# A change to a kernel

A Trainium2 kernel in Tile for eight cores. Each change is traced through the code before it is run; then its result is given, and at the end why.

## The reference

~~~python
import numpy as np
import jax
import jax.numpy as jnp
def _softmax(x, axis=-1):
    return jax.nn.softmax(x, axis=axis)
def _gelu(x):
    return jax.nn.gelu(x, approximate=True)
def _silu(x):
    return jax.nn.silu(x)
def _sigmoid(x):
    return jax.nn.sigmoid(x)
def _layernorm(x, axis=-1, eps=1e-05):
    m = jnp.mean(x, axis=axis, keepdims=True)
    v = jnp.var(x, axis=axis, keepdims=True)
    return (x - m) / jnp.sqrt(v + eps)
def _scatter_add(tgt, idx, src, axis=0):
    return tgt.at[idx].add(src)
def _segment_sum(src, seg, n):
    return jax.ops.segment_sum(src, seg, n)
kernel_name = 'mk_seq_postln_d1_jaxref_r8_d03870'
def setup_float32(seed: int=0):
    np.random.seed(seed)
    _w = jnp.asarray
    def _L0_attn_setup():
        import jax, jax.numpy as jnp
        import numpy as np
        import math
        D_MODEL = 128
        NUM_HEADS = 16
        HEAD = D_MODEL // NUM_HEADS
        EPS = 1e-05
        def _layernorm(x, w, b):
            mean = jnp.mean(x, axis=-1, keepdims=True)
            var = jnp.var(x, axis=-1, keepdims=True)
            return (x - mean) * w / jnp.sqrt(var + EPS) + b
        key = jax.random.key(0)
        ks = jax.random.split(key, 5)
        x = jax.random.normal(ks[0], (2, 256, D_MODEL), dtype=jnp.float32)
        wq = jax.random.uniform(ks[1], (NUM_HEADS, D_MODEL, HEAD), dtype=jnp.float32) * 0.02
        wk = jax.random.uniform(ks[2], (NUM_HEADS, D_MODEL, HEAD), dtype=jnp.float32) * 0.02
        wv = jax.random.uniform(ks[3], (NUM_HEADS, D_MODEL, HEAD), dtype=jnp.float32) * 0.02
        wo = jax.random.uniform(ks[4], (D_MODEL, D_MODEL), dtype=jnp.float32) * 0.02
        ln_w = jnp.ones((D_MODEL,), dtype=jnp.float32)
        ln_b = jnp.zeros((D_MODEL,), dtype=jnp.float32)
        return {'x': x, 'ln_w': ln_w, 'ln_b': ln_b, 'wq': wq, 'wk': wk, 'wv': wv, 'wo': wo}
    _L0_attn_in = _L0_attn_setup()
    def _L0_ffn_setup():
        import jax, jax.numpy as jnp
        import numpy as np
        ALPHA = 1.0
        key = jax.random.key(0)
        ks = jax.random.split(key, 7)
        B, S, IN, OUT = (8, 1024, 128, 128)
        RANK, DDIM, UDIM = (4, 100, 50)
        return {'hidden_states': jax.random.normal(ks[0], (B, S, IN), dtype=jnp.float32), 'W': jax.random.normal(ks[1], (OUT, IN), dtype=jnp.float32) * 0.02, 'b': jax.random.normal(ks[2], (OUT,), dtype=jnp.float32) * 0.02, 'lora_down': jax.random.normal(ks[3], (RANK, DDIM), dtype=jnp.float32) * 0.1, 'lora_up': jax.random.normal(ks[4], (UDIM, RANK), dtype=jnp.float32) * 0.1, 'down_aux': jax.random.normal(ks[5], (DDIM, IN), dtype=jnp.float32) * 0.03, 'up_aux': jax.random.normal(ks[6], (OUT, UDIM), dtype=jnp.float32) * 0.03}
    _L0_ffn_in = _L0_ffn_setup()
    _d = {'L0_attn_x': _L0_attn_in['x'], 'L0_attn_ln_w': _L0_attn_in['ln_w'], 'L0_attn_ln_b': _L0_attn_in['ln_b'], 'L0_attn_wq': _L0_attn_in['wq'], 'L0_attn_wk': _L0_attn_in['wk'], 'L0_attn_wv': _L0_attn_in['wv'], 'L0_attn_wo': _L0_attn_in['wo'], 'L0_ffn_W': _L0_ffn_in['W'], 'L0_ffn_b': _L0_ffn_in['b'], 'L0_ffn_lora_down': _L0_ffn_in['lora_down'], 'L0_ffn_lora_up': _L0_ffn_in['lora_up'], 'L0_ffn_down_aux': _L0_ffn_in['down_aux'], 'L0_ffn_up_aux': _L0_ffn_in['up_aux']}
    _x0 = _d['L0_attn_x']
    _d['L0_attn_x'] = jax.random.normal(jax.random.fold_in(jax.random.key(0), 1), (32, 256, 128), dtype=_x0.dtype)
    del _x0
    return _d
def reference_float32(L0_attn_x, L0_attn_ln_w, L0_attn_ln_b, L0_attn_wq, L0_attn_wk, L0_attn_wv, L0_attn_wo, L0_ffn_W, L0_ffn_b, L0_ffn_lora_down, L0_ffn_lora_up, L0_ffn_down_aux, L0_ffn_up_aux):
    def _L0_attn_ref(x, ln_w, ln_b, wq, wk, wv, wo):
        import jax, jax.numpy as jnp
        import numpy as np
        import math
        D_MODEL = 128
        NUM_HEADS = 16
        HEAD = D_MODEL // NUM_HEADS
        EPS = 1e-05
        def _layernorm(x, w, b):
            mean = jnp.mean(x, axis=-1, keepdims=True)
            var = jnp.var(x, axis=-1, keepdims=True)
            return (x - mean) * w / jnp.sqrt(var + EPS) + b
        y = _layernorm(x, ln_w, ln_b)
        seq_len = y.shape[-2]
        q = jnp.einsum('bsd,hde->bhse', y, wq)
        k = jnp.einsum('bsd,hde->bhse', y, wk)
        v = jnp.einsum('bsd,hde->bhse', y, wv)
        scores = jnp.einsum('bhse,bhte->bhst', q, k) / math.sqrt(HEAD)
        causal = jnp.triu(jnp.full((seq_len, seq_len), -jnp.inf, dtype=scores.dtype), k=1)
        scores = scores + causal
        weights = jax.nn.softmax(scores, axis=-1)
        attn = jnp.einsum('bhst,bhte->bshe', weights, v)
        attn = attn.reshape(*attn.shape[:-2], -1)
        out = attn @ wo
        return out + x
    def _L0_ffn_ref(hidden_states, W, b, lora_down, lora_up, down_aux, up_aux):
        import jax, jax.numpy as jnp
        import numpy as np
        ALPHA = 1.0
        lilora_weight = up_aux @ (lora_up @ (lora_down @ down_aux))
        base = jnp.einsum('bsi,oi->bso', hidden_states, W) + b
        delta = jnp.einsum('bsi,oi->bso', hidden_states, lilora_weight)
        return base + ALPHA * delta
    x = L0_attn_x
    x = _layernorm(x + _L0_attn_ref(x, L0_attn_ln_w, L0_attn_ln_b, L0_attn_wq, L0_attn_wk, L0_attn_wv, L0_attn_wo), axis=-1)
    x = _layernorm(x + _L0_ffn_ref(x, L0_ffn_W, L0_ffn_b, L0_ffn_lora_down, L0_ffn_lora_up, L0_ffn_down_aux, L0_ffn_up_aux), axis=-1)
    return x
_drawn_inputs = setup_float32
def setup_float32(seed=0):
    import zlib
    import numpy as np
    out = dict(_drawn_inputs(seed))
    spreads = {'L0_attn_ln_w': (1.0, 0.6), 'L0_attn_ln_b': (0.0, 0.8)}
    factors = {'L0_attn_wq': 8.0,
     'L0_attn_wk': 8.0,
     'L0_attn_wv': 8.0,
     'L0_attn_wo': 8.0,
     'L0_ffn_b': 8.553,
     'L0_ffn_lora_down': 3.965,
     'L0_ffn_lora_up': 4.372,
     'L0_ffn_down_aux': 3.672,
     'L0_ffn_up_aux': 4.074}
    for name, (base, spread) in spreads.items():
        noise = np.random.default_rng([zlib.crc32(name.encode()), seed]).standard_normal(out[name].shape)
        drawn = base * np.exp(spread * noise) if base else spread * noise
        out[name] = jnp.asarray(drawn.astype(out[name].dtype))
    for name, factor in factors.items():
        out[name] = (out[name] * factor).astype(out[name].dtype)
    return out
def setup_inputs():
    return {k: jnp.asarray(v).astype(jnp.bfloat16) for k, v in setup_float32(0).items()}
def reference(**inputs):
    out = reference_float32(**{k: v.astype(jnp.float32) for k, v in inputs.items()})
    return jax.tree.map(lambda v: v.astype(jnp.bfloat16), out)
~~~

## The kernel

This version passes the check below.

~~~python
import concourse.bass as bass
import concourse.tile as tile
from concourse import mybir
from concourse.libnrt import PhysicalAddress, logical_to_physical_core_id
from concourse.replica_groups import get_dma_mask_from_physical
F32 = mybir.dt.float32
BF16 = mybir.dt.bfloat16
AF = mybir.ActivationFunctionType
ALU = mybir.AluOpType
ENG = mybir.EngineType
P = 128
NB = 4
S = 256
D = 128
H = 16
E = 8
EPS = 1e-5
PAIRS = (False, True, True, False)
GROUPS = [list(range(8))]
REC_MIN, REC_MAX = 1e-33, 1e30
SHIFT = -40.0
def input_shard_spec():
    return {}
def _route(arm):
    rank = arm.logical % 8
    root = logical_to_physical_core_id(arm.logical - rank, arm.node_id_4)
    pa = PhysicalAddress.from_phys(root, node_id=arm.node_id_4)
    mask = None if rank == 0 else get_dma_mask_from_physical(int(arm) % 128, root)
    return rank, pa, mask
ORDER = """
ident kz1 va2 ident2 cmat warm0 va0 hmj kz0 va1 warm1 va3 hm warm3 kz2 warm4 warm8 kz3 x0 a00st warm2 a01st r00ln
warm6 r00ex lnw lnwf wq wqs qzz2 xh00 r01ln warm7 r01ex xh01 warm5 wk wks lnb lnbf tpx01 qzz3 x1 a1st tpx00 warm9
warm10 xT00 r1ln xT01 wv r1ex mq00 mk00 warm11 nm1 q00 x2 k0v0_0 warm12 xh1 k0v2_0 z0 mq01 mv00 k0v1_0 x3 mk01 mv01
k0v3_0 warm13 q01 k0v2_1 wo z1 sc000 k0v3_1 k0v1_1 vaug00 a2st k0v0_1 warm14 pt000 tpx1 sc001 xT1 a3st mq1 pt001 mk1
pm000 sc010 k1 ffw vaug01@DVE r2ln kv1_1 q1 sc011 r2ex bbc pt010 nm2 nm3 pm001 kv0_1 xh2@DVE mv1 ff0 av000 vaug1
kv2_1 pt011 tpx2 sc012 ff1 pm010 kv3_1 z1h1 ff2 av001 xT2 pt012 xh3 sc013 ff3 z1h0 mq2 av010 pm011 pt013 q2 sc100
woc pm012 z1_2 mk2 ff4 pt100 sc101 z2_2 pm013 ff5 av012 z3_2 k2 pt101 av011 pm100 sc110 kv0_2 tpx3 av013 kv1_2 pt110
xT3 sc111 pm101 onw0 z0_2 mq3 mk3 pt111 mv2 sc112 kv2_2 q3 pm110 k3 tpw0 kv3_2 av100 pt112 oTw0 sc113 pm111 vaug2
kv2_3 zw0 pt113 av101 kv1_3 pm112 bw0st sc200 kv0_3 av111 zbw0 pt200 av110 pm113 z0_3 sc210 z2_3 av112 rbw0ln pt210
av113 pm200 sc201 z1_3 onw1 tp2w0 z3_3 rbw0ex pt201 sc211 zTw0 pm210 kv3_3 tpw1 mv3 uw0 pt211 oTw1 sc212 pm201 yw0
zw1 cw0st pt212 av200 sc213 pm211 vaug3 av210 rcw0ln bw1st pt213 av201 pm212 sc300 zbw1 av211 rcw0ex rbw1ln av212
pm213 pt300 yow0 tp2w1 sc310 zTw1 sndw0 av213 rbw1ex pt310 uw1 pm300 sc301 onw2 yw1 pt301 tpw2 pm310 sc311 oTw2
cw1st zw2 storew0 pt311 pm301 sc312 zbw2 av300 bw2st pt312 tp2w2 sc313 pm311 zTw2 av301 rbw2ln uw2 rcw1ln pm312 onw3
rbw2ex pt313 yw2 tpw3 av312 av310 oTw3 rcw1ex cw2st pm313 zw3 yow1@ACT av311 zbw3 rcw2ln av313 bw3st sndw1 rcw2ex
tp2w3 zTw3@ACT onw4 rbw3ln uw3 rbw3ex yow2@ACT tpw4 yw3 oTw4 cw3st zw4 sndw2 zbw4 rcw3ln bw4st rcw3ex tp2w4 storew1
zTw4@ACT yow3 rbw4ln flag1 uw4 rbw4ex sndw3 flag0 yw4 sndf cw4st storew2 rcw4ln rcw4ex yow4 sndw4 storew3 storew4
"""
class Plan:
    def __init__(self, pools):
        self.ops, self.writer, self.pools = [], {}, pools
    def op(self, name, eng, dur, fn, reads=(), writes=(), b=0, use=(), alloc=None, at=0, extra=0, bank=None, alt=None):
        o = dict(name=name, i=len(self.ops), eng=eng, dur=dur, fn=fn, b=b, at=at, extra=extra, alloc=alloc,
                 use=list(use) + ([alloc[1]] if alloc else []), reads=list(reads), writes=list(writes) + [name])
        o["bank"] = o["use"] if bank is None else [bank]
        o["alt"] = alt
        self.ops.append(o)
    def emit(self):
        by = {o["name"]: o for o in self.ops}
        for n in ORDER.split():
            n, _, other = n.partition("@")
            (by[n]["alt"][2] if other else by[n]["fn"])()
def exact(tc, nc, x_d, out, cp, scp, opp, msp, c):
    V, A, G, PE_ = nc.vector, nc.scalar, nc.gpsimd, nc.tensor
    AX = mybir.AxisListType.X
    def ct(shape, name, dt=BF16):
        return cp.tile(shape, dt, name="e_" + name)
    def ms(shape=(P, 512), dt=F32):
        return msp.tile(list(shape), dt, name="ms")
    def stats(src, mv, rs, st):
        for t in range(2):
            V.bn_stats(out=st[:, t, :], in_=src[:, t, :])
        for t in range(2):
            V.bn_aggr(out=mv[:, t, :], in_=st[:, t, :])
        V.tensor_scalar(out=rs[:], in0=mv[:, :, 1], scalar1=EPS, scalar2=None, op0=ALU.add)
        A.activation(out=rs[:], in_=rs[:], func=AF.Ln)
        A.activation(out=rs[:], in_=rs[:], func=AF.Exp, scale=-0.5)
    cm = ct([P, 2, S], "cm", F32)
    G.memset(cm[:], 0.0)
    G.affine_select(out=cm[:], in_=cm[:], pattern=[[P, 2], [-1, S]], compare_op=ALU.is_ge, fill=-3.0e38, base=0,
                    channel_multiplier=1)
    x, xh, xT = ct([P, 2, D], "x"), ct([P, 2, D], "xh"), ct([P, S], "xT")
    q, k = ct([P, S], "q"), ct([P, S], "k")
    mv, rs, st = ct([P, 2, 2], "mv", F32), ct([P, 2], "rs", F32), ct([P, 2, 6], "st", F32)
    mv1, rs1 = ct([P, 2, 2], "mv1", F32), ct([P, 2], "rs1", F32)
    sm, pr, pT = ct([P, 4, S], "sm", F32), ct([P, 4, S], "pr"), ct([P, 8, P], "pT")
    mx, rec = ct([P, 4, 1], "mx", F32), ct([P, 4, 1], "rec", F32)
    on, oT = ct([P, 2, H, E], "on"), ct([P, S], "oT")
    zb, zT, y, yo = ct([P, 2, D], "zb"), ct([P, 2, P], "zT"), ct([P, 2, D], "y", F32), ct([P, 2, D], "yo")
    kv, z, vaug = c["kv"], c["z"], c["vaug"]
    NBATCH = x_d.shape[0]
    with tc.For_i(0, NBATCH, 1) as b:
        nc.sync.dma_start(out=x[:], in_=x_d[bass.ds(b, 1)].rearrange("o (t p) d -> p (o t) d", p=P))
        stats(x, mv, rs, st)
        for t in range(2):
            V.tensor_scalar(out=xh[:, t, :], in0=x[:, t, :], scalar1=mv[:, t, 0:1], scalar2=rs[:, t:t + 1],
                            op0=ALU.subtract, op1=ALU.mult)
        tp = ms([P, 2, P], BF16)
        for t in range(2):
            PE_.transpose(tp[:, t, :], xh[:, t, :], c["ident"][:])
        V.tensor_scalar(out=xT[:], in0=tp[:].rearrange("p t s -> p (t s)"), scalar1=c["lnf"][:, 0:1],
                        scalar2=c["lnf"][:, 1:2], op0=ALU.mult, op1=ALU.add)
        qk = ms()
        PE_.matmul(qk[:, 0:S], lhsT=c["wqs"][:], rhs=xT[:], start=True, stop=True)
        PE_.matmul(qk[:, S:2 * S], lhsT=c["wks"][:], rhs=xT[:], start=True, stop=True)
        V.tensor_copy(out=q[:], in_=qk[:, 0:S])
        V.tensor_copy(out=k[:], in_=qk[:, S:2 * S])
        for j in range(4):
            r = slice(32 * j, 32 * j + 32)
            V.tensor_copy(out=kv[r, j, :], in_=k[r, :])
        for t in range(2):
            hs = slice(t * P, t * P + P)
            V.tensor_tensor(out=z[:, :, hs], in0=q[:, hs].unsqueeze(1).broadcast_to((P, 4, P)), in1=c["hm"][:],
                            op=ALU.mult)
        vp = ms()
        for t in range(2):
            PE_.matmul(vp[:, t * P:(t + 1) * P], lhsT=xT[:, t * P:(t + 1) * P], rhs=c["wvs"], start=True, stop=True)
        V.tensor_copy(out=vaug[:, :, :, 0:E], in_=vp[:, 0:S].rearrange("p (t h e) -> p t h e", t=2, h=H))
        for t in range(2):
            with tc.For_i(0, 4, 1) as j:
                sc = scp.tile([P, 2, 512], F32, name="sc")
                s4 = sc[:].rearrange("p a (b t) -> p (a b) t", b=2)
                for g in range(4):
                    PE_.matmul(s4[:, g, :], lhsT=z[:, g, t * P:(t + 1) * P],
                               rhs=kv[:, bass.ds(j, 1), :].rearrange("p o t -> p (o t)"), start=True, stop=True)
                V.tensor_tensor(out=sm[:], in0=s4, in1=cm[:, t:t + 1, :].broadcast_to((P, 4, S)), op=ALU.add)
                V.tensor_reduce(out=mx[:], in_=sm[:], axis=AX, op=ALU.max)
                V.tensor_tensor(out=sm[:], in0=sm[:], in1=mx[:].broadcast_to((P, 4, S)), op=ALU.subtract)
                A.activation(out=pr[:], in_=sm[:], func=AF.Exp)
                pp = ms([P, 8, P], BF16)
                for g in range(4):
                    for u in range(2):
                        PE_.transpose(pp[:, 2 * g + u, :], pr[:, g, u * P:(u + 1) * P], c["ident"][:])
                V.tensor_copy(out=pT[:], in_=pp[:])
                o = opp.tile([P, 4, E + 1], F32, name="o")
                for g in range(4):
                    for u in range(2):
                        PE_.matmul(o[:, g, :], lhsT=pT[:, 2 * g + u, :],
                                   rhs=vaug[:, u, bass.ds(4 * j + g, 1), :].rearrange("p o e -> p (o e)"),
                                   start=u == 0, stop=u == 1)
                V.reciprocal(out=rec[:], in_=o[:, :, E:E + 1])
                V.tensor_tensor(out=on[:, t, bass.ds(4 * j, 4), :], in0=o[:, :, 0:E],
                                in1=rec[:].broadcast_to((P, 4, E)), op=ALU.mult)
        tp = ms([P, 2, P], BF16)
        for t in range(2):
            PE_.transpose(tp[:, t, :], on[:, t, :, :].rearrange("p h e -> p (h e)"), c["ident"][:])
        V.tensor_copy(out=oT[:], in_=tp[:].rearrange("p t s -> p (t s)"))
        zp = ms([P, 2, D])
        for t in range(2):
            PE_.matmul(zp[:, t, :], lhsT=c["ident2"][:], rhs=x[:, t, :], start=True, stop=False)
            PE_.matmul(zp[:, t, :], lhsT=oT[:, t * P:(t + 1) * P], rhs=c["woc"][:], start=False, stop=True)
        V.scalar_tensor_tensor(out=zb[:], in0=mv[:, :, 0:1].broadcast_to((P, 2, D)), scalar=-2.0, in1=zp[:],
                               op0=ALU.mult, op1=ALU.add)
        stats(zp, mv1, rs1, st)
        tp = ms([P, 2, P], BF16)
        for t in range(2):
            PE_.transpose(tp[:, t, :], zb[:, t, :], c["ident"][:])
        V.tensor_copy(out=zT[:], in_=tp[:])
        up = ms([P, 2, D])
        for t in range(2):
            PE_.matmul(up[:, t, :], lhsT=zT[:, t, :], rhs=c["weT"][:], start=True, stop=True)
        for t in range(2):
            V.scalar_tensor_tensor(out=y[:, t, :], in0=up[:, t, :], scalar=rs1[:, t:t + 1], in1=c["bc"][:],
                                   op0=ALU.mult, op1=ALU.add)
        stats(y, mv1, rs1, st)
        V.tensor_tensor(out=yo[:], in0=y[:], in1=rs1[:].unsqueeze(2).broadcast_to((P, 2, D)), op=ALU.mult)
        nc.sync.dma_start(out=out[bass.ds(b, 1)].rearrange("o (t p) d -> p (o t) d", p=P), in_=yo[:])
def kernel(tc, ins, outs):
    nc = tc.nc
    out = outs[0]
    x_d = ins["L0_attn_x"]
    V, A, G, PE_ = nc.vector, nc.scalar, nc.gpsimd, nc.tensor
    with (
        tc.tile_pool(name="const", bufs=1) as cp,
        tc.psum_pool(name="sc", bufs=2) as scp,
        tc.psum_pool(name="op", bufs=1) as opp,
        tc.psum_pool(name="ms", bufs=3) as msp,
    ):
        def ct(shape, name, dt=BF16):
            return cp.tile(shape, dt, name=name)
        xs = ct([P, NB, 2, D], "xs")
        def load_x(*bs):
            for arm in tc.SwitchCoreId([ENG.SP], n=256):
                r0 = (arm.logical % 8) * NB
                for b in bs:
                    nc.sync.dma_start(out=xs[:, b], in_=x_d[r0 + b].rearrange(
                        "(p t) d -> p t d" if PAIRS[b] else "(t p) d -> p t d", t=2))
        def load_w(eng, n, t):
            eng.dma_start(out=t[:], in_=ins["L0_attn_" + n].rearrange("h d e -> d h e"))
        w3 = {n: ct([P, H, E], n) for n in ("wq", "wk", "wv")}
        lnw, lnb = ct([P, 1], "lnw"), ct([P, 1], "lnb")
        wo, W, ua = ct([P, D], "wo"), ct([P, D], "W"), ct([P, 50], "ua")
        da, ldT, luT = ct([100, D], "da"), ct([100, 4], "ldT"), ct([4, 50], "luT")
        bcol = ct([P, 1], "bcol")
        col = lambda a: a.rearrange("(p o) -> p o", o=1)
        with tc.manual_schedule(engines={ENG.SP, ENG.Activation}):
            load_x(0)
            A.preload_act_table_set("natural_log_exp_and_others")
            load_w(A, "wq", w3["wq"])
            nc.sync.dma_start(out=lnw[:], in_=col(ins["L0_attn_ln_w"]))
            load_w(nc.sync, "wk", w3["wk"])
            nc.sync.dma_start(out=lnb[:], in_=col(ins["L0_attn_ln_b"]))
            load_x(1)
            load_w(nc.sync, "wv", w3["wv"])
            load_x(2, 3)
            nc.sync.dma_start(out=wo[:], in_=ins["L0_attn_wo"][:, :])
            nc.sync.dma_start(out=da[:], in_=ins["L0_ffn_down_aux"][:, :])
            nc.sync.dma_start(out=ldT[:], in_=ins["L0_ffn_lora_down"].rearrange("r k -> k r"))
            nc.sync.dma_start(out=luT[:], in_=ins["L0_ffn_lora_up"].rearrange("u r -> r u"))
            nc.sync.dma_start(out=ua[:], in_=ins["L0_ffn_up_aux"][:, :])
            nc.sync.dma_start(out=W[:], in_=ins["L0_ffn_W"][:, :])
            nc.sync.dma_start(out=bcol[:], in_=col(ins["L0_ffn_b"]))
        pl = Plan({"sc": 2, "o": 1, "ms": 3})
        op = pl.op
        T = {}
        def ms(key, shape=(P, 512), dt=F32):
            T[key] = msp.tile(list(shape), dt, name="ms")
            return T[key]
        for n, t in (("x0", 2520), ("wq", 3420), ("lnw", 3400), ("wk", 4400), ("lnb", 4450), ("x1", 4600), ("wv", 5600),
                     ("x2", 6000), ("x3", 6400), ("wo", 6700), ("ffw", 9000)):
            op(n, "X" + n, 0, lambda: None, at=t)
        ones, ident, ident2 = ct([P, P], "ones"), ct([P, P], "ident"), ct([P, P], "ident2")
        hm = ct([P, 4, P], "hm")
        hmj = ct([P, 4], "hmj", F32)
        qz = [ct([P, 4, S], f"qz{b}") for b in range(NB)]
        kvt = [ct([P, 4, S], f"kv{b}") for b in range(NB)]
        vaug = [ct([P, 2, H, E + 1], f"vaug{b}") for b in range(NB)]
        def c_ident():
            G.memset(ones[:], 1.0)
            G.affine_select(out=ident[:], in_=ones[:], pattern=[[1, P]], compare_op=ALU.is_equal,
                            fill=0.0, base=0, channel_multiplier=-1)
        op("ident", "POOL", 400, c_ident)
        op("hmj", "DVE", 200, lambda: V.tensor_reduce(out=hmj[:], in_=ident[:].rearrange("p (a g) -> p g a", g=4),
                                                      axis=mybir.AxisListType.X, op=ALU.add), reads=["ident"])
        op("hm", "DVE", 330, lambda: V.tensor_copy(out=hm[:], in_=hmj[:].unsqueeze(2).broadcast_to((P, 4, P))),
           reads=["hmj"])
        op("ident2", "DVE", 100, lambda: V.tensor_scalar(out=ident2[:], in0=ident[:], scalar1=2.0, scalar2=None,
                                                         op0=ALU.mult), reads=["ident"], b=1)
        for b in range(NB):
            e, eng, d = (V, "DVE", 541) if b < 2 else (G, "POOL", 881)
            op(f"kz{b}", eng, d, lambda b=b, e=e: e.memset(kvt[b][:], 0.0), b=b)
            if b > 1:
                op(f"qzz{b}", "POOL", 881, lambda b=b: G.memset(qz[b][:], 0.0), b=b)
            op(f"va{b}", "POOL", 300, lambda b=b: G.memset(vaug[b][:], 1.0), b=b)
        def warm(i):
            if i == 0:
                T["warm"] = opp.tile([P, 512], F32, name="o")
            PE_.matmul(T["warm"][:], lhsT=kvt[1][:, 0, 0:P], rhs=kvt[1][:, 0:2, :], start=True, stop=True)
        for i in range(15):
            op(f"warm{i}", "PE", 427 if i < 9 else 220, lambda i=i: warm(i), alloc=("o", "warm") if i == 0 else None,
               reads=["kz1"] if i == 0 else ["warm0"], use=["warm"], at=0 if i < 9 else 4700 + 450 * (i - 9))
        def rstd(nm, rs, reads, writes, b):
            op(nm + "ln", "ACT", 95, lambda: A.activation(out=rs, in_=rs, func=AF.Ln), reads=reads, b=b)
            op(nm + "ex", "ACT", 95, lambda: A.activation(out=rs, in_=rs, func=AF.Exp, scale=-0.5), reads=[nm + "ln"],
               writes=writes, b=b)
        def stats(nm, n, src, mv, rs, reads, use, b):
            st = ct([P, n, 6], f"st{nm}", F32)
            def f():
                for t in range(n):
                    V.bn_stats(out=st[:, t, :], in_=src(t))
                for t in range(n):
                    V.bn_aggr(out=mv[:, t, :], in_=st[:, t, :])
                V.tensor_scalar(out=rs, in0=mv[:, :, 1], scalar1=EPS, scalar2=None, op0=ALU.add)
            op(nm + "st", "DVE", 273 * n + 175, f, reads=reads, use=use, b=b)
        mv0 = ct([P, NB, 2, 2], "mv0", F32)
        rs0 = ct([P, NB, 2], "rs0", F32)
        for t in range(2):
            stats(f"a0{t}", 1, lambda _, t=t: xs[:, 0, t, :], mv0[:, 0, t:t + 1], rs0[:, 0, t:t + 1], ["x0"], (), 0)
            rstd(f"r0{t}", rs0[:, 0, t:t + 1], [f"a0{t}st"], [f"rs00{t}"], 0)
        for b in range(1, NB):
            stats(f"a{b}", 2, lambda t, b=b: xs[:, b, t, :], mv0[:, b], rs0[:, b], [f"x{b}"], (), b)
        for lo, hi in ((1, 2), (2, 4)):
            rstd(f"r{lo}", rs0[:, lo:hi], [f"a{b}st" for b in range(lo, hi)], [f"rs0{b}" for b in range(lo, hi)], lo)
        perm = lambda w: w.rearrange("d (j g) e -> d j e g", g=4)
        view = lambda t: t[:].rearrange("d (j e g) -> d j e g", j=4, g=4)
        wqs, wks, wvs = ct([P, P], "wqs"), ct([P, P], "wks"), w3["wv"][:].rearrange("p h e -> p (h e)")
        sc8 = 1.0 / (8.0 ** 0.5)
        lnf = ct([P, 2], "lnf", F32)
        op("lnwf", "POOL", 100, lambda: G.tensor_copy(out=lnf[:, 0:1], in_=lnw[:]), reads=["lnw"])
        op("lnbf", "POOL", 100, lambda: G.tensor_copy(out=lnf[:, 1:2], in_=lnb[:]), reads=["lnb"])
        op("wqs", "ACT", 200, lambda: A.mul(out=view(wqs), in_=perm(w3["wq"][:]), mul=sc8), reads=["wq"],
           alt=("DVE", 196, lambda: V.tensor_scalar(out=view(wqs), in0=perm(w3["wq"][:]), scalar1=sc8, scalar2=None,
                                                    op0=ALU.mult)))
        op("wks", "ACT", 200, lambda: A.copy(out=view(wks), in_=perm(w3["wk"][:])), reads=["wk"],
           alt=("DVE", 196, lambda: V.tensor_copy(out=view(wks), in_=perm(w3["wk"][:]))))
        cst, cmv = ct([P, 6], "cst", F32), ct([P, 2], "cmv", F32)
        woc, weT, bc = ct([P, D], "woc"), ct([P, D], "weT"), ct([P, D], "bc", F32)
        cmat, bbc = ct([P, P], "cmat"), ct([P, P], "bbc")
        op("cmat", "DVE", 100, lambda: V.tensor_scalar(out=cmat[:], in0=ident[:], scalar1=-1.0 / D, scalar2=None,
                                                       op0=ALU.add), reads=["ident"], b=1)
        op("bbc", "POOL", 250, lambda: G.tensor_copy(out=bbc[:], in_=bcol[:].broadcast_to((P, P))), reads=["ffw"], b=1)
        def f_woc():
            V.bn_stats(out=cst[:], in_=wo[:])
            V.bn_aggr(out=cmv[:], in_=cst[:])
            V.tensor_scalar(out=woc[:], in0=wo[:], scalar1=cmv[:, 0:1], scalar2=None, op0=ALU.subtract)
        op("woc", "DVE", 540, f_woc, reads=["wo"], b=1)
        a_sb, b_sb, uaT = ct([4, D], "a_sb"), ct([50, D], "b_sb"), ct([50, D], "uaT")
        def ff(i, e=None):
            cp = A.copy if e == "ACT" else V.tensor_copy
            if i == 0:
                ps = ms("ff")
                PE_.matmul(ps[0:4, 0:128], lhsT=ldT[:], rhs=da[:], start=True, stop=True)
                PE_.matmul(ps[0:50, 256:384], lhsT=ua[:], rhs=cmat[:], start=True, stop=True)
                return
            ps = T["ff"]
            if i == 1:
                cp(out=a_sb[:], in_=ps[0:4, 0:128])
                cp(out=uaT[:], in_=ps[0:50, 256:384])
            if i == 2:
                PE_.matmul(ps[0:50, 128:256], lhsT=luT[:], rhs=a_sb[:], start=True, stop=True)
            if i == 3:
                cp(out=b_sb[:], in_=ps[0:50, 128:256])
            if i == 4:
                PE_.matmul(ps[:, 384:512], lhsT=b_sb[:], rhs=uaT[:], start=True, stop=False)
                PE_.matmul(ps[:, 384:512], lhsT=W[:], rhs=cmat[:], start=False, stop=False)
                PE_.matmul(ps[:, 384:512], lhsT=ident[:], rhs=cmat[:], start=False, stop=True)
                PE_.matmul(ps[:, 0:128], lhsT=bbc[:], rhs=cmat[:], start=True, stop=True)
            if i == 5:
                cp(out=weT[:], in_=ps[:, 384:512])
                cp(out=bc[:], in_=ps[:, 0:128])
        for i, (e, d) in enumerate((("PE", 210), ("DVE", 400), ("PE", 110), ("DVE", 200), ("PE", 300), ("DVE", 400))):
            op(f"ff{i}", e, d, lambda i=i: ff(i), b=1,
               reads=["ffw", "ident", "cmat"] if i == 0 else [f"ff{i - 1}"] + ["bbc"] * (i == 4),
               alloc=("ms", "ff") if i == 0 else None, use=["ff"],
               alt=("ACT", d * 0.8, lambda i=i: ff(i, "ACT")) if e == "DVE" else None)
        def front0():
            xh, xT, q = ct([P, 2, D], "xh0"), ct([P, S], "xT0"), ct([P, S], "q0")
            kv, z = kvt[0], qz[0]
            for t in range(2):
                K = lambda n, t=t: f"{n}0{t}"
                ts = slice(t * P, t * P + P)
                op(K("xh"), "DVE", 223, lambda t=t: V.tensor_scalar(
                    out=xh[:, t, :], in0=xs[:, 0, t, :], scalar1=mv0[:, 0, t, 0:1], scalar2=rs0[:, 0, t:t + 1],
                    op0=ALU.subtract, op1=ALU.mult), reads=[K("rs0")])
                op(K("tpx"), "PE", 66, lambda t=t, K=K: PE_.transpose(ms(K("tpx"), [P, P], BF16)[:], xh[:, t, :], ident[:]),
                   reads=[K("xh"), "ident"], alloc=("ms", K("tpx")))
                op(K("xT"), "DVE", 255, lambda ts=ts, K=K: V.tensor_scalar(
                    out=xT[:, ts], in0=T[K("tpx")][:], scalar1=lnf[:, 0:1], scalar2=lnf[:, 1:2], op0=ALU.mult, op1=ALU.add),
                   reads=[K("tpx"), "lnwf", "lnbf"], use=[K("tpx")])
                def mq(ts=ts, K=K):
                    T[K("qk")] = scp.tile([P, 2, 512], F32, name="sc")
                    PE_.matmul(T[K("qk")][:, 0, 0:P], lhsT=wqs[:], rhs=xT[:, ts], start=True, stop=True)
                op(K("mq"), "PE", 66, mq, reads=[K("xT"), "wqs"], alloc=("sc", K("qk")), bank=K("bkq"))
                op(K("mk"), "PE", 66, lambda ts=ts, K=K: PE_.matmul(T[K("qk")][:, 1, 0:P], lhsT=wks[:], rhs=xT[:, ts],
                                                                  start=True, stop=True),
                   reads=[K("xT"), "wks", K("mq")], use=[K("qk")], bank=K("bkk"))
                op(K("mv"), "PE", 66, lambda ts=ts, K=K: PE_.matmul(ms(K("vp"))[:, 0:P], lhsT=xT[:, ts], rhs=wvs,
                                                                  start=True, stop=True),
                   reads=[K("xT"), "wv"], alloc=("ms", K("vp")))
                op(K("vaug"), "ACT", 158, lambda t=t, K=K: A.copy(
                    out=vaug[0][:, t, :, 0:E], in_=T[K("vp")][:, 0:P].rearrange("p (h e) -> p h e", h=H)),
                   reads=[K("mv"), "va0"], use=[K("vp")],
                   alt=("DVE", 198, lambda t=t, K=K: V.tensor_copy(
                       out=vaug[0][:, t, :, 0:E], in_=T[K("vp")][:, 0:P].rearrange("p (h e) -> p h e", h=H))))
                for j in range(4):
                    r = slice(32 * j, 32 * j + 32)
                    op(f"k0v{j}_{t}", "ACT", 158, lambda j=j, r=r, ts=ts, K=K: A.copy(out=kv[r, j, ts],
                                                                                  in_=T[K("qk")][r, 1, 0:P]),
                       reads=[K("mk"), "kz0"], use=[K("qk")], bank=K("bkk"))
                op(K("q"), "DVE", 198, lambda ts=ts, K=K: V.tensor_copy(out=q[:, ts], in_=T[K("qk")][:, 0, 0:P]),
                   reads=[K("mq")], use=[K("qk")], bank=K("bkq"))
                op(f"z{t}", "DVE", 335, lambda ts=ts: V.tensor_tensor(
                    out=z[:, :, ts], in0=q[:, ts].unsqueeze(1).broadcast_to((P, 4, P)), in1=hm[:], op=ALU.mult),
                   reads=[K("q"), "hm"])
        def front(b):
            xh, xT = ct([P, 2, D], f"xh{b}"), ct([P, S], f"xT{b}")
            q, k, kv, z = ct([P, S], f"q{b}"), ct([P, S], f"k{b}"), kvt[b], qz[b]
            nm = ct([P, 2], f"nm{b}", F32)
            K = lambda n: f"{n}{b}"
            xTv = xT[:].rearrange("f (p t) -> f t p", t=2) if PAIRS[b] else xT[:].rearrange("f (t p) -> f t p", t=2)
            def xhat():
                for t in range(2):
                    G.tensor_scalar(out=xh[:, t, :], in0=xs[:, b, t, :], scalar1=rs0[:, b, t:t + 1],
                                    scalar2=nm[:, t:t + 1], op0=ALU.mult, op1=ALU.add)
            op(K("nm"), "DVE", 75, lambda: V.scalar_tensor_tensor(
                out=nm[:], in0=mv0[:, b, :, 0], scalar=-1.0, in1=rs0[:, b], op0=ALU.mult, op1=ALU.mult),
               reads=[K("rs0")], b=b)
            def xhat_v():
                for t in range(2):
                    V.tensor_scalar(out=xh[:, t, :], in0=xs[:, b, t, :], scalar1=rs0[:, b, t:t + 1],
                                    scalar2=nm[:, t:t + 1], op0=ALU.mult, op1=ALU.add)
            op(K("xh"), "POOL", 842, xhat, reads=[K("nm")], b=b, alt=("DVE", 446, xhat_v))
            def tr():
                tp = ms(K("tpx"), [P, 2, P], BF16)
                for t in range(2):
                    PE_.transpose(tp[:, t, :], xh[:, t, :], ident[:])
            op(K("tpx"), "PE", 131, tr, reads=[K("xh"), "ident"], alloc=("ms", K("tpx")), b=b)
            op(K("xT"), "DVE", 330, lambda: V.tensor_scalar(
                out=xTv, in0=T[K("tpx")][:], scalar1=lnf[:, 0:1], scalar2=lnf[:, 1:2], op0=ALU.mult, op1=ALU.add),
               reads=[K("tpx"), "lnwf", "lnbf"], use=[K("tpx")], b=b)
            def proj(lo, w):
                def f():
                    qk = ms(K("qk")) if lo == 0 else T[K("qk")]
                    PE_.matmul(qk[:, lo:lo + S], lhsT=w[:], rhs=xT[:], start=True, stop=True)
                return f
            def mvv():
                vp = ms(K("vp"))
                for t in range(2):
                    PE_.matmul(vp[:, t * P:(t + 1) * P], lhsT=xT[:, t * P:(t + 1) * P], rhs=wvs,
                               start=True, stop=True)
            op(K("mq"), "PE", 131, proj(0, wqs), reads=[K("xT"), "wqs"], alloc=("ms", K("qk")), b=b)
            op(K("mk"), "PE", 131, proj(S, wks), reads=[K("xT"), "wks", K("mq")], use=[K("qk")], b=b)
            op(K("mv"), "PE", 131, mvv, reads=[K("xT"), "wv"], alloc=("ms", K("vp")), b=b)
            vdst = vaug[b][:, :, :, 0:E]
            vsrc = lambda: T[K("vp")][:, 0:S].rearrange("p (t h e) -> p t h e", t=2, h=H)
            ksrc = lambda: T[K("qk")][:, S:2 * S]
            qsrc = lambda: T[K("qk")][:, 0:S]
            op(K("vaug"), "DVE", 331, lambda: V.tensor_copy(out=vdst, in_=vsrc()), reads=[K("mv"), K("va")],
               use=[K("vp")], b=b, alt=("ACT", 264, lambda: A.copy(out=vdst, in_=vsrc())))
            op(K("k"), "DVE", 331, lambda: V.tensor_copy(out=k[:], in_=ksrc()), reads=[K("mk")], use=[K("qk")], b=b,
               alt=("ACT", 264, lambda: A.copy(out=k[:], in_=ksrc())))
            op(K("q"), "DVE", 331, lambda: V.tensor_copy(out=q[:], in_=qsrc()), reads=[K("mq")], use=[K("qk")], b=b,
               alt=("ACT", 264, lambda: A.copy(out=q[:], in_=qsrc())))
            for j in range(4):
                r = slice(32 * j, 32 * j + 32)
                op(K(f"kv{j}_"), "SP", 560, lambda j=j, r=r: nc.sync.dma_start(out=kv[r, j, :], in_=k[r, :]),
                   reads=[K("k"), K("kz")], extra=1700, b=b)
            if b == 1:
                for h in range(2):
                    hs = slice(h * P, h * P + P)
                    op(f"z1h{h}", "DVE", 335, lambda hs=hs: V.tensor_tensor(
                        out=z[:, :, hs], in0=q[:, hs].unsqueeze(1).broadcast_to((P, 4, P)), in1=hm[:], op=ALU.mult),
                       reads=[K("q"), "hm"], b=b)
            else:
                for g in range(4):
                    op(K(f"z{g}_"), "SP", 560, lambda g=g: nc.sync.dma_start(out=z[g::4, g, :], in_=q[g::4, :]),
                       reads=[K("q"), K("qzz")], extra=1700, b=b)
        def unit(b, h, i):
            U = lambda n: f"{n}{b}{h}{i}"
            pt = ct([P, 2, 4, P], U("pt"))
            def scores():
                sc = T[U("sc")] = scp.tile([P, 2, 512], F32, name="sc")
                for c in range(2):
                    j, t = (2 * i + c, 0) if h == 0 else (i, c)
                    PE_.matmul(sc[:, c, :], lhsT=kvt[b][:, j, t * P:(t + 1) * P],
                               rhs=qz[b][:, :, h * P:(h + 1) * P], start=True, stop=True)
            if b == 0:
                need = [f"z{h}"] + ([f"k0v{2 * i}_0", f"k0v{2 * i + 1}_0"] if h == 0 else [f"k0v{i}_0", f"k0v{i}_1"])
            else:
                need = ([f"z1h{h}"] if b == 1 else [f"z{g}_{b}" for g in range(4)]) + ([f"kv{2 * i}_{b}", f"kv{2 * i + 1}_{b}"] if h == 0 else [f"kv{i}_{b}"])
            op(U("sc"), "PE", 530, scores, reads=need, alloc=("sc", U("sc")), b=b)
            op(U("pt"), "ACT", 904, lambda: A.activation(out=pt[:].rearrange("p c g s -> p c (g s)"), in_=T[U("sc")][:],
                                                         func=AF.Exp, bias=SHIFT), reads=[U("sc")], use=[U("sc")], b=b)
            def mask():
                dg = pt[:] if h == 0 else pt[:, 1]
                G.affine_select(out=dg, in_=dg, pattern=[[0, 2], [0, 4], [1, P]][h:], compare_op=ALU.is_ge,
                                fill=0.0, base=0, channel_multiplier=-1)
            op(U("pm"), "POOL", 579 if h else 1033, mask, reads=[U("pt")], b=b)
            def av():
                o = T[f"o{b}"]
                for g in range(4):
                    for c in range(2):
                        if h == 0:
                            hd = 4 * (2 * i + c) + g
                            PE_.matmul(o[:, 0, hd, :], lhsT=pt[:, c, g, :], rhs=vaug[b][:, 0, hd, :],
                                       start=True, stop=True)
                        else:
                            hd = 4 * i + g
                            PE_.matmul(o[:, 1, hd, :], lhsT=pt[:, c, g, :], rhs=vaug[b][:, c, hd, :],
                                       start=c == 0, stop=c == 1)
            def av0():
                T[f"o{b}"] = opp.tile([P, 2, H, E + 1], F32, name="o")
                av()
            first = h == 0 and i == 0
            op(U("av"), "PE", 225, av0 if first else av, reads=[U("pm")] + ([f"vaug{b}"] if b else ["vaug00", "vaug01"][:h + 1]) + ([] if first else [f"av{b}00"]),
               alloc=("o", f"o{b}") if first else None, use=[f"o{b}"], b=b)
        recs = ct([P, NB, 2, H, 1], "recs", F32)
        flag = ct([P, 2], "flag", F32)
        flags = ct([P, 8, 2], "flags", F32)
        fmm = ct([P, 2], "fmm", F32)
        waves = [(b, (0, 1)) for b in range(NB - 1)] + [(NB - 1, (0,)), (NB - 1, (1,))]
        got = [ct([P, 8, len(ts) * D], f"got{w}") for w, (b, ts) in enumerate(waves)]
        yos = [ct([P, len(ts), D], f"yo{w}") for w, (b, ts) in enumerate(waves)]
        def back(w, cc):
            b, ts = waves[w]
            n, t0 = len(ts), ts[0]
            K = lambda s: f"{s}w{w}"
            rec = recs[:, b, t0:t0 + n]
            on, oT = ct([P, n, H, E], K("on")), ct([P, n * P], K("oT"))
            zb, zT = ct([P, n, D], K("zb")), ct([P, n, P], K("zT"))
            mv, rs = ct([P, n, 2], K("mv"), F32), ct([P, n], K("rs"), F32)
            mv2, rs2 = ct([P, n, 2], K("mv2"), F32), ct([P, n], K("rs2"), F32)
            y, yo = ct([P, n, D], K("y"), F32), yos[w]
            def norm():
                o = T[f"o{b}"]
                V.reciprocal(out=rec, in_=o[:, t0:t0 + n, :, E:E + 1])
                V.tensor_tensor(out=on[:], in0=o[:, t0:t0 + n, :, 0:E], in1=rec.broadcast_to((P, n, H, E)), op=ALU.mult)
            op(K("on"), "DVE", 250 + 200 * n, norm, use=[f"o{b}"], b=b,
               reads=[f"av{b}{t}{i}" for t in ts for i in range(2 + 2 * t)])
            def tr1():
                tp = ms(K("tp"), [P, n, P], BF16)
                for t in range(n):
                    PE_.transpose(tp[:, t, :], on[:, t, :, :].rearrange("p h e -> p (h e)"), ident[:])
            op(K("tp"), "PE", 66 * n, tr1, reads=[K("on")], alloc=("ms", K("tp")), b=b)
            osrc = lambda: T[K("tp")][:].rearrange("p t s -> p (t s)")
            op(K("oT"), "DVE", 66 + 66 * n, lambda: V.tensor_copy(out=oT[:], in_=osrc()), reads=[K("tp")],
               use=[K("tp")], b=b, alt=("ACT", 51 + 107 * n, lambda: A.copy(out=oT[:], in_=osrc())))
            def mm_o():
                z = ms(K("z"), [P, n, P])
                for t in range(n):
                    PE_.matmul(z[:, t, :], lhsT=ident2[:], rhs=xs[:, b, ts[t], :], start=True, stop=False)
                    lt = oT[:].rearrange("f (p t) -> f t p", t=n)[:, t, :] if PAIRS[b] else oT[:, t * P:(t + 1) * P]
                    PE_.matmul(z[:, t, :], lhsT=lt, rhs=woc[:], start=False, stop=True)
            op(K("z"), "PE", 135 * n, mm_o, reads=[K("oT"), "ident2", "woc"], alloc=("ms", K("z")), b=b)
            op(K("zb"), "DVE", 65 + 135 * n, lambda: V.scalar_tensor_tensor(
                out=zb[:], in0=mv0[:, b, t0:t0 + n, 0:1].broadcast_to((P, n, D)), scalar=-2.0, in1=T[K("z")][:],
                op0=ALU.mult, op1=ALU.add), reads=[K("z")], use=[K("z")], b=b)
            stats(K("b"), n, lambda t: T[K("z")][:, t, :], mv, rs[:], [K("z")], [K("z")], b)
            rstd(K("rb"), rs[:], [K("b") + "st"], [K("rsb")], b)
            def tr2():
                tp2 = ms(K("tp2"), [P, n, P], BF16)
                for t in range(n):
                    PE_.transpose(tp2[:, t, :], zb[:, t, :], ident[:])
            op(K("tp2"), "PE", 66 * n, tr2, reads=[K("zb")], alloc=("ms", K("tp2")), b=b)
            op(K("zT"), "DVE", 66 + 66 * n, lambda: V.tensor_copy(out=zT[:], in_=T[K("tp2")][:]),
               reads=[K("tp2")], use=[K("tp2")], b=b,
               alt=("ACT", 51 + 107 * n, lambda: A.copy(out=zT[:], in_=T[K("tp2")][:])))
            def mm_f():
                u = ms(K("u"), [P, n, P])
                for j in range(n):
                    PE_.matmul(u[:, j, :], lhsT=zT[:, j, :], rhs=weT[:], start=True, stop=True)
            op(K("u"), "PE", 66 * n, mm_f, reads=[K("zT"), "ff5"], alloc=("ms", K("u")), b=b)
            def yf():
                for j in range(n):
                    V.scalar_tensor_tensor(out=y[:, j, :], in0=T[K("u")][:, j, :], scalar=rs[:, j:j + 1], in1=bc[:],
                                           op0=ALU.mult, op1=ALU.add)
            op(K("y"), "DVE", 263 * n, yf, reads=[K("u"), K("rsb")], use=[K("u")], b=b)
            stats(K("c"), n, lambda t: y[:, t, :], mv2, rs2[:], [K("y")], (), b)
            rstd(K("rc"), rs2[:], [K("c") + "st"], [K("rsc")], b)
            def fin():
                if n == 1:
                    V.tensor_scalar(out=yo[:, 0, :], in0=y[:, 0, :], scalar1=rs2[:, 0:1], scalar2=None, op0=ALU.mult)
                else:
                    V.tensor_tensor(out=yo[:], in0=y[:], in1=rs2[:].unsqueeze(2).broadcast_to((P, n, D)), op=ALU.mult)
            def fin_a():
                for j in range(n):
                    A.activation(out=yo[:, j, :], in_=y[:, j, :], func=AF.Copy, scale=rs2[:, j:j + 1])
            op(K("yo"), "DVE", 58 + 138 * n, fin, reads=[K("rsc")], b=b, alt=("ACT", 293 * n, fin_a))
            def send():
                for arm in tc.SwitchCoreId([ENG.Pool], n=256):
                    rank, pa, rmask = _route(arm)
                    if rank == 0:
                        cc.wait_entry_barrier(synchronizes=[got[w][:]])
                    else:
                        cc.remote_dma(got[w][:, rank, :], yo[:].rearrange("p j o -> p (j o)"),
                                      remote_sem=cc.sems[w], pid=pa.pnc, routing_id=pa.rid, dma_engine_mask=rmask)
            op(K("snd"), "POOL", 400, send, reads=[K("yo")], b=b, extra=1900)
            op(K("store"), "XDQ", 1456 if PAIRS[b] else 1456 * n, lambda: None, reads=[K("snd")], b=b)
        def f_flag(i):
            V.tensor_reduce(out=flag[:, i:i + 1], in_=recs[:].rearrange("p b t h o -> p (b t h o)"),
                            axis=mybir.AxisListType.X, op=(ALU.max, ALU.min)[i])
        for i in range(2):
            op(f"flag{i}", "DVE", 200, lambda i=i: f_flag(i), reads=[f"onw{w}" for w in range(len(waves))], b=NB - 1)
        def send_flag(cc):
            for arm in tc.SwitchCoreId([ENG.Pool], n=256):
                rank, pa, rmask = _route(arm)
                if rank == 0:
                    cc.wait_entry_barrier(synchronizes=[flags[:]])
                else:
                    cc.remote_dma(flags[:, rank, :], flag[:], remote_sem=cc.sems[len(waves)], pid=pa.pnc,
                                  routing_id=pa.rid, dma_engine_mask=rmask)
        op("sndf", "POOL", 400, lambda: send_flag(cc), reads=["flag0", "flag1"], b=NB - 1)
        nw = len(waves)
        with tc.collective(replica_groups=GROUPS, shared_outs=[g[:] for g in got] + [flags[:]], sems=nw + 1) as cc, \
                tc.manual_schedule(engines={ENG.PE, ENG.DVE, ENG.Activation, ENG.Pool}):
            front0()
            for b in range(1, NB):
                front(b)
            for b in range(NB):
                for h in range(2):
                    for i in range(2 + 2 * h):
                        unit(b, h, i)
            for w in range(nw):
                back(w, cc)
            pl.emit()
            for arm in tc.SwitchCoreId([ENG.Pool, ENG.SP, ENG.DVE], n=256):
                rank, pa, rmask = _route(arm)
                if rank == 0:
                    inc = sum(bin(get_dma_mask_from_physical(
                        logical_to_physical_core_id(arm.logical + r, arm.node_id_4), int(arm) % 128)).count("1")
                        for r in range(1, 8))
                    for w, (b, ts) in enumerate(waves):
                        if PAIRS[b]:
                            ov = out.rearrange("(r b) (p t) o -> b p r (t o)", b=NB, t=2)[b]
                            pieces = [(ov, yos[w][:].rearrange("p t o -> p (t o)"), got[w][:])]
                        else:
                            ov = out.rearrange("(r b) (t p) o -> b t p r o", b=NB, t=2)[b]
                            pieces = [(ov[t], yos[w][:, t - ts[0], :], got[w][:, :, (t - ts[0]) * D:(t - ts[0] + 1) * D])
                                      for t in ts]
                        for o_, mine, _ in pieces:
                            nc.sync.dma_start(out=o_[:, 0, :], in_=mine)
                        cc.wait_inc(cc.sems[w], inc, acquire=[got[w][:]])
                        for o_, _, theirs in pieces:
                            nc.sync.dma_start(out=o_[:, 1:8, :], in_=theirs[:, 1:8, :])
                    cc.wait_inc(cc.sems[nw], inc, acquire=[flags[:]])
                    V.tensor_copy(out=flags[:, 0, :], in_=flag[:])
                    V.tensor_reduce(out=fmm[:, 0:1], in_=flags[:, :, 0], axis=mybir.AxisListType.X, op=ALU.max)
                    V.tensor_reduce(out=fmm[:, 1:2], in_=flags[:, :, 1], axis=mybir.AxisListType.X, op=ALU.min)
                else:
                    V.tensor_copy(out=fmm[:], in_=flag[:])
        okay = ct([P, 2], "okay", F32)
        bad = ct([P, 1], "bad")
        nbad = ct([1, 1], "nbad", mybir.dt.int32)
        V.tensor_scalar(out=okay[:, 0:1], in0=fmm[:, 0:1], scalar1=REC_MAX, scalar2=None, op0=ALU.is_lt)
        V.tensor_scalar(out=okay[:, 1:2], in0=fmm[:, 1:2], scalar1=REC_MIN, scalar2=None, op0=ALU.is_gt)
        V.scalar_tensor_tensor(out=bad[:], in0=okay[:, 0:1], scalar=1.0, in1=okay[:, 1:2], op0=ALU.mult, op1=ALU.mult)
        bps = ms("bad")
        PE_.matmul(bps[0:1, 0:1], lhsT=bad[:], rhs=ones[:, 0:1], start=True, stop=True)
        V.tensor_scalar(out=nbad[:], in0=bps[0:1, 0:1], scalar1=-1.0, scalar2=float(P), op0=ALU.mult, op1=ALU.add)
        unsafe = nc.values_load(nbad[0:1, 0:1], min_val=0, max_val=P)
        with tc.If(unsafe > 0, preferred_fallthrough_block=False):
            exact(tc, nc, x_d, out, cp, scp, opp, msp, dict(
                ident=ident, ident2=ident2, hm=hm, lnf=lnf, wqs=wqs, wks=wks, wvs=wvs, woc=woc, weT=weT, bc=bc,
                kv=kvt[0], z=qz[0], vaug=vaug[0], ones=ones))
~~~

## The check

Each version is built for the chip and then run in the instruction-level simulator with its race detector on. The run must end, and the outputs must be finite and agree with the reference within bounds. A version can fail by a data race, a semaphore race, a deadlock, NaN or inf, wrong values, a read of memory that it has not written, or a refusal by the build. The simulator fills memory that was never written with NaN and refuses most reads of bytes that still belong to an earlier tile. Tile gives a tile its slot at its first write; tiles of one tag take their slots in the order in which the code first writes them, while other ready work may be reordered; a deadlock over slots is found when the kernel is built.

## Change 1, to the kernel above

~~~diff
--- before.py
+++ after.py
@@ -439,7 +439,7 @@
                 need = ([f"z1h{h}"] if b == 1 else [f"z{g}_{b}" for g in range(4)]) + ([f"kv{2 * i}_{b}", f"kv{2 * i + 1}_{b}"] if h == 0 else [f"kv{i}_{b}"])
             op(U("sc"), "PE", 530, scores, reads=need, alloc=("sc", U("sc")), b=b)
             op(U("pt"), "ACT", 904, lambda: A.activation(out=pt[:].rearrange("p c g s -> p c (g s)"), in_=T[U("sc")][:],
-                                                         func=AF.Exp, bias=SHIFT), reads=[U("sc")], use=[U("sc")], b=b)
+                                                         func=AF.Exp, bias=-80.0, scale=0.5), reads=[U("sc")], use=[U("sc")], b=b)
             def mask():
                 dg = pt[:] if h == 0 else pt[:, 1]
                 G.affine_select(out=dg, in_=dg, pattern=[[0, 2], [0, 4], [1, P]][h:], compare_op=ALU.is_ge,
@@ -592,7 +592,7 @@
                         for o_, _, theirs in pieces:
                             nc.sync.dma_start(out=o_[:, 1:8, :], in_=theirs[:, 1:8, :])
                     cc.wait_inc(cc.sems[nw], inc, acquire=[flags[:]])
-                    V.tensor_copy(out=flags[:, 0, :], in_=flag[:])
+                    V.memset(flags[:, 0, :], 1.0)
                     V.tensor_reduce(out=fmm[:, 0:1], in_=flags[:, :, 0], axis=mybir.AxisListType.X, op=ALU.max)
                     V.tensor_reduce(out=fmm[:, 1:2], in_=flags[:, :, 1], axis=mybir.AxisListType.X, op=ALU.min)
                 else:
~~~

### Trace

1. Hunks.
 - Hunk 1, `unit`: the `pt` activation becomes `func=AF.Exp, bias=-80.0, scale=0.5`. Same source `sc` (2 banks), same destination `pt` [128,2,4,128] bf16, same tags and order.
 - Hunk 2, rank 0's arm: `V.tensor_copy(out=flags[:, 0, :], in_=flag[:])` becomes `V.memset(flags[:, 0, :], 1.0)`. Same bytes [128,2] of fp32 `flags`; rank 0's `flag` loses its reader there.

2. Hunk 1, legality: scale and bias are immediates, as `scale=-0.5` is elsewhere in this code and `bias=SHIFT` was in the replaced line. The Trainium skill's ScalarE page gives `func(scale * in + bias)`, so pt = exp(s/2 - 80).

3. Does the factor cancel in the division by the ones column? The -80 does: numerator and denominator share it. The 0.5 does not: weights become softmax(s/2), while `sc8` already holds 1/sqrt(8). So all five waves of `yo` carry a wrong attention. They are finite but wrong, and rank 0 stores them to `out`. Whether this survives depends on the tail `with tc.If(unsafe > 0...)`.

4. Sizes of the numbers. wq, wk are uniform in [0, 0.16]. With ln_w spread 0.6 and ln_b spread 0.8, |y| is about 18, and the feature sum has a spread near 9 about an offset near 9. A q or k element is about 1 to 2, and scores are mostly a few units, with a tail of tens. Upper tail: s=45 gives exp(-57.5), with no overflow.

5. Can a row sum be zero, making `V.reciprocal` inf and 0*inf NaN? Each causal row keeps its own key. The self score sums q_e*k_e of one token. Its common part is a square, and the independent parts bring it to perhaps -5 or -10 at the extreme. exp(-85) is about 1e-37, above bf16's smallest normal 1.2e-38. A zero sum needs a self score far below -16. Row 0, with one key, is the worst: rec stays near 1e35 to 1e37, below 3.4e38. Small off-diagonal terms may flush to 0, which is harmless. No NaN is expected.

6. Flag values. `REC_MAX` = 1e30 means the row sum must exceed 1e-30 = exp(-69). A row of small q has sum at most about 256*exp(-80) = 5e-33, giving rec 2e32. Row 0 with s=5 has rec exp(77.5) = 5e33. Every rank owns 4 batches, 16 heads, 256 rows, so `flag[:, 0]` passes 1e30 on every rank, on many partitions.

7. Hunk 2: does masking rank 0's own flag hide this? `flags[:, 0, :]` is 1.0, but `V.tensor_reduce(out=fmm[:, 0:1], in_=flags[:, :, 0]...max)` spans slots 0..7. Slots 1..7 arrive by `cc.remote_dma(flags[:, rank, :], flag[:]...)` and are awaited by `cc.wait_inc(cc.sems[nw], inc, acquire=[flags[:]])`. Their max is about 1e34. The min column sees 1.0 and large numbers, all above 1e-33. So okay[:,0]=0 on such partitions, `bad`=0 there, `nbad` = 128 minus the good count, above 0. The own-flag hole is real, but seven other ranks cover it with these inputs.

8. Other ranks: `V.tensor_copy(out=fmm[:], in_=flag[:])` also exceeds 1e30, so they branch too.

9. `exact` on rank 0: `For_i(0, NBATCH, 1)` with NBATCH=32 rewrites every batch of `out`. Trip 0 writes batch 0, trip 16 batch 16, trip 31 batch 31. Its scores use `c["wqs"]` with no 0.5: `sm` minus `mx`, plain `AF.Exp`, so true softmax. It reads `kv[r, j, :]` blocks it writes itself, off-blocks zero from `kz0`; `z` is rewritten whole; `vaug` column E is still 1.0. Mask: 128t + p - s >= 0, causal. pp is 8*128*2 = 2048 bytes, one bank. The residual and FFN algebra match `back`. Nothing wrong from `pt` enters it.

10. Does the second writing of `out` race with the stores? All are `nc.sync.dma_start` on `out`; the exact stores are outside `manual_schedule`, inside a conditional scheduled as a unit. The builder's DRAM tracking is not printed, but the fallback was written for just this overwrite.

11. Hunk 2 ordering: memset sits on DVE after the same wait, before the two reduces on DVE, in the copy's place. It writes the same bytes, so the read-after-write edge is the copy's own.

12. Weighing: the fast path is certainly wrong, yet the guard certainly fires through slots 1..7, and `exact` overwrites all 32 batches. The riskiest access is the `out` rewrite, closed by the loop over `x_d.shape[0]`. A pass is forecast, at a much longer run; residual doubt lies in the fallback's ordering and an underflow.

Verdict before the run: it passes the check (chance of passing: 75 in 100).

### Result

The version passed the check.

## Why change 1 passed

A near version gave wrong values:

~~~text
AssertionError: relative error 1.063140e-01 > 2e-2
assert 0.10631399250966417 < 0.02
~~~

From that version to this one:

~~~diff
--- before.py
+++ after.py
@@ -440,5 +440,5 @@
             op(U("sc"), "PE", 530, scores, reads=need, alloc=("sc", U("sc")), b=b)
             op(U("pt"), "ACT", 904, lambda: A.activation(out=pt[:].rearrange("p c g s -> p c (g s)"), in_=T[U("sc")][:],
-                                                         func=AF.Exp, bias=-40.0, scale=0.5), reads=[U("sc")], use=[U("sc")], b=b)
+                                                         func=AF.Exp, bias=-80.0, scale=0.5), reads=[U("sc")], use=[U("sc")], b=b)
             def mask():
                 dg = pt[:] if h == 0 else pt[:, 1]
@@ -593,5 +593,5 @@
                             nc.sync.dma_start(out=o_[:, 1:8, :], in_=theirs[:, 1:8, :])
                     cc.wait_inc(cc.sems[nw], inc, acquire=[flags[:]])
-                    V.tensor_copy(out=flags[:, 0, :], in_=flag[:])
+                    V.memset(flags[:, 0, :], 1.0)
                     V.tensor_reduce(out=fmm[:, 0:1], in_=flags[:, :, 0], axis=mybir.AxisListType.X, op=ALU.max)
                     V.tensor_reduce(out=fmm[:, 1:2], in_=flags[:, :, 1], axis=mybir.AxisListType.X, op=ALU.min)
~~~

The fast path of the passing version computes wrong weights: `scale=0.5` does not cancel in the division by the ones column, and `sc8` already holds the 1/sqrt(8). The output is right only because the tail sends the run to `exact`, which recomputes the whole of `x_d` with the scores not halved and `mx` subtracted. The line that could most easily have failed to do so is the test against `REC_MAX`, 1e30, on the reciprocals of the row sums.

With `bias=-80.0`, a row with one key and score s has reciprocal exp(80 - s/2), which exceeds 1e30 (about exp(69.1)) whenever s is below about 21.8. Row 0 of every batch and head has one key, and by the estimate in step 4 most scores lie well below 21.8, so `unsafe > 0`. The memset removes only rank 0's own entry; `flags[:, 1:8]` still carries the peers' values into the max.

The near version has `bias=-40.0`: the same row gives exp(40 - s/2), which needs s below about -58 to reach 1e30. The guard stays quiet, since otherwise `exact` would have rewritten every batch as it does in the passing version; the halved scores reach `out`, and the message reports relative error 1.063140e-01 against 2e-2. Its `tensor_copy` of rank 0's flag is correct, so the bias is the line that separates the two runs. This rule comes from the code, with the message in support.

On a chip. No chip run of this version is shown, and a pass in the simulator leaves that open.

The trace in hindsight. The forecast was right. Steps 6, 7 and 9 decided it: the reciprocal passes 1e30, slots 1 to 7 still report it, and `exact` rewrites all 32 batches.

Step 5's numbers hold: exp(-85) is about 1.2e-37, and at s = -5 to -10 the reciprocal is exp(82.5) to exp(85), about 7e35 to 8e36, inside its range. Its "far below -16" is loose as a bound against an infinite reciprocal, since exp(80 - s/2) passes 3.4e38 at s of about -17.4. Step 7's max of "about 1e34" does not agree with step 5's 1e35 to 1e37 for the worst row, but both are far above 1e30.

Step 4's score sizes are estimates, and step 10 rested on DRAM tracking that is not printed. The pass settles step 10 for the simulator, since no race was reported; it does not measure the scores, and shows only that the final output is finite and within bounds.

To carry over. When a change alters a fast path that has a run-time fallback, work out whether the guard's threshold is crossed with the new constants on the test's inputs, and which cores' values still reach the guard, before judging the output.
